# Attention: the per-step work order on TensorE comes from a fill table, with the first pass running five tiles ahead and the copy-out steps moved to match

A Trainium2 kernel in raw Bass, reviewed for correctness before it was run.

## The reference

~~~python
import numpy as np
import jax
import jax.numpy as jnp
def _softmax(x, axis=-1):
    return jax.nn.softmax(x, axis=axis)
def _gelu(x):
    return jax.nn.gelu(x, approximate=True)
def _silu(x):
    return jax.nn.silu(x)
def _sigmoid(x):
    return jax.nn.sigmoid(x)
def _layernorm(x, axis=-1, eps=1e-05):
    m = jnp.mean(x, axis=axis, keepdims=True)
    v = jnp.var(x, axis=axis, keepdims=True)
    return (x - m) / jnp.sqrt(v + eps)
def _scatter_add(tgt, idx, src, axis=0):
    return tgt.at[idx].add(src)
def _segment_sum(src, seg, n):
    return jax.ops.segment_sum(src, seg, n)
kernel_name = 'mk_xattn_seq_d2_seqx_r2_9c2c71'
def setup_inputs(seed: int=0):
    np.random.seed(seed)
    _w = jnp.asarray
    def _rec_inputs():
        import jax
        import jax.numpy as jnp
        _rk = jax.random.key(seed)
        x = -0.0002928 + 1 * jax.random.normal(jax.random.fold_in(_rk, 1), (2, 1024, 512), jnp.float32)
        _lenS = 1024 - jax.random.randint(jax.random.fold_in(_rk, 7), (2,), 0, max(1, 1024 // 4) + 1, jnp.int32)
        _lenS2 = 2048 - jax.random.randint(jax.random.fold_in(_rk, 8), (2,), 0, max(1, 2048 // 4) + 1, jnp.int32)
        _ctx_1024P = jax.random.normal(jax.random.fold_in(_rk, 11), (2, 16, 512), jnp.float32)
        _ctx_1024c = jax.random.dirichlet(jax.random.fold_in(_rk, 511), 0.3 * jnp.ones((16,), jnp.float32), (2, 2048))
        _ctx_1024t = jnp.einsum('bsk,bkd->bsd', _ctx_1024c, _ctx_1024P)
        _ctx_1024t = _ctx_1024t * jax.lax.rsqrt(jnp.mean(jnp.square(_ctx_1024t)) + 1e-12) * 0.953939
        ctx_1024 = -1.52775e-05 + 0.999936 * (_ctx_1024t + 0.3 * jax.random.normal(jax.random.fold_in(_rk, 611), (2, 2048, 512), jnp.float32))
        _validS = jnp.arange(1024)[None, :] < _lenS[:, None]
        _validS2 = jnp.arange(2048)[None, :] < _lenS2[:, None]
        _causal = jnp.tril(jnp.ones((1024, 1024), dtype=bool))
        mask_1x1xSxS_ik0 = jnp.where(jnp.broadcast_to(_validS[0:1, None, None, :], (1, 1, 1024, 1024)), 0, 1).astype(jnp.int32)
        return (x, ctx_1024, mask_1x1xSxS_ik0)
    x, ctx_1024, mask_1x1xSxS_ik0 = _rec_inputs()
    def _L0_xattn_setup():
        import jax, jax.numpy as jnp
        import numpy as np
        DIM = 512
        NUM_HEADS = 16
        HEAD_DIM = DIM // NUM_HEADS
        FF = 4 * DIM
        B, T, S = (8, 256, 2048)
        def _perceiver_layer(x, inp, Wq, bq, Wk, bk, Wv, bv, Wo, bo, W1, b1, W2, b2):
            b, t, _ = x.shape
            s = inp.shape[1]
            q = (x @ Wq + bq).reshape(b, t, NUM_HEADS, HEAD_DIM)
            k = (inp @ Wk + bk).reshape(b, s, NUM_HEADS, HEAD_DIM)
            v = (inp @ Wv + bv).reshape(b, s, NUM_HEADS, HEAD_DIM)
            attn = jnp.einsum('bthd,bshd->bhts', q, k)
            attn = jax.nn.softmax(attn / jnp.sqrt(jnp.float32(HEAD_DIM)), axis=-1)
            out = jnp.einsum('bhts,bshd->bthd', attn, v).reshape(b, t, DIM)
            attn_out = out @ Wo + bo
            x = x + attn_out
            h = jax.nn.gelu(x @ W1 + b1, approximate=True)
            x = x + (h @ W2 + b2)
            return x
        key = jax.random.key(seed)
        ks = jax.random.split(key, 14)
        sc = 1.0 / np.sqrt(DIM)
        inp = {'x': jax.random.normal(ks[0], (B, T, DIM), jnp.float32), 'inp': jax.random.normal(ks[1], (B, S, DIM), jnp.float32), 'Wq': jax.random.normal(ks[2], (DIM, DIM), jnp.float32) * sc, 'bq': jnp.zeros((DIM,), jnp.float32), 'Wk': jax.random.normal(ks[3], (DIM, DIM), jnp.float32) * sc, 'bk': jnp.zeros((DIM,), jnp.float32), 'Wv': jax.random.normal(ks[4], (DIM, DIM), jnp.float32) * sc, 'bv': jnp.zeros((DIM,), jnp.float32), 'Wo': jax.random.normal(ks[5], (DIM, DIM), jnp.float32) * sc, 'bo': jnp.zeros((DIM,), jnp.float32), 'W1': jax.random.normal(ks[6], (DIM, FF), jnp.float32) * sc, 'b1': jnp.zeros((FF,), jnp.float32), 'W2': jax.random.normal(ks[7], (FF, DIM), jnp.float32) * (1.0 / np.sqrt(FF)), 'b2': jnp.zeros((DIM,), jnp.float32)}
        return inp
    _L0_xattn_all = _L0_xattn_setup()
    _L0_xattn_in = {k: v for k, v in _L0_xattn_all.items() if k in ('Wq', 'bq', 'Wk', 'bk', 'Wv', 'bv', 'Wo', 'bo', 'W1', 'b1', 'W2', 'b2')}
    del _L0_xattn_all
    def _L1_xattn_setup():
        import jax, jax.numpy as jnp
        import numpy as np
        D_MODEL = 512
        NHEAD = 16
        D_FF = 2048
        B = 2
        S = 1024
        EPS = 1e-05
        def _mha(q_in, k_in, v_in, qw, qb, kw, kb, vw, vb, ow, ob, mask):
            b, sq, d = q_in.shape
            sk = k_in.shape[1]
            hd = d // NHEAD
            q = (q_in @ qw + qb).reshape(b, sq, NHEAD, hd).transpose(0, 2, 1, 3)
            k = (k_in @ kw + kb).reshape(b, sk, NHEAD, hd).transpose(0, 2, 1, 3)
            v = (v_in @ vw + vb).reshape(b, sk, NHEAD, hd).transpose(0, 2, 1, 3)
            scores = jnp.einsum('bhqd,bhkd->bhqk', q, k) / jnp.sqrt(jnp.float32(hd))
            if mask is not None:
                scores = jnp.where(mask == 0, jnp.float32(-1000000000.0), scores)
            attn = jax.nn.softmax(scores, axis=-1)
            out = jnp.einsum('bhqk,bhkd->bhqd', attn, v)
            out = out.transpose(0, 2, 1, 3).reshape(b, sq, d)
            return out @ ow + ob
        def _layernorm(x, g, b):
            mu = jnp.mean(x, axis=-1, keepdims=True)
            var = jnp.var(x, axis=-1, keepdims=True)
            return (x - mu) * jax.lax.rsqrt(var + EPS) * g + b
        key = jax.random.key(seed)
        ks = jax.random.split(key, 16)
        sc = 0.02
        inp = {'tgt': jax.random.normal(ks[0], (B, S, D_MODEL), jnp.float32), 'memory': jax.random.normal(ks[1], (B, S, D_MODEL), jnp.float32), 'tgt_mask': jnp.tril(jnp.ones((S, S), jnp.int32))[None, None, :, :], 'sa_qw': jax.random.normal(ks[2], (D_MODEL, D_MODEL), jnp.float32) * sc, 'sa_qb': jnp.zeros((D_MODEL,), jnp.float32), 'sa_kw': jax.random.normal(ks[3], (D_MODEL, D_MODEL), jnp.float32) * sc, 'sa_kb': jnp.zeros((D_MODEL,), jnp.float32), 'sa_vw': jax.random.normal(ks[4], (D_MODEL, D_MODEL), jnp.float32) * sc, 'sa_vb': jnp.zeros((D_MODEL,), jnp.float32), 'sa_ow': jax.random.normal(ks[5], (D_MODEL, D_MODEL), jnp.float32) * sc, 'sa_ob': jnp.zeros((D_MODEL,), jnp.float32), 'ca_qw': jax.random.normal(ks[6], (D_MODEL, D_MODEL), jnp.float32) * sc, 'ca_qb': jnp.zeros((D_MODEL,), jnp.float32), 'ca_kw': jax.random.normal(ks[7], (D_MODEL, D_MODEL), jnp.float32) * sc, 'ca_kb': jnp.zeros((D_MODEL,), jnp.float32), 'ca_vw': jax.random.normal(ks[8], (D_MODEL, D_MODEL), jnp.float32) * sc, 'ca_vb': jnp.zeros((D_MODEL,), jnp.float32), 'ca_ow': jax.random.normal(ks[9], (D_MODEL, D_MODEL), jnp.float32) * sc, 'ca_ob': jnp.zeros((D_MODEL,), jnp.float32), 'w1': jax.random.normal(ks[10], (D_MODEL, D_FF), jnp.float32) * sc, 'b1': jnp.zeros((D_FF,), jnp.float32), 'w2': jax.random.normal(ks[11], (D_FF, D_MODEL), jnp.float32) * sc, 'b2': jnp.zeros((D_MODEL,), jnp.float32), 'g1': jnp.ones((D_MODEL,), jnp.float32), 'be1': jnp.zeros((D_MODEL,), jnp.float32), 'g2': jnp.ones((D_MODEL,), jnp.float32), 'be2': jnp.zeros((D_MODEL,), jnp.float32), 'g3': jnp.ones((D_MODEL,), jnp.float32), 'be3': jnp.zeros((D_MODEL,), jnp.float32)}
        return inp
    _L1_xattn_all = _L1_xattn_setup()
    _L1_xattn_in = {k: v for k, v in _L1_xattn_all.items() if k in ('sa_qw', 'sa_qb', 'sa_kw', 'sa_kb', 'sa_vw', 'sa_vb', 'sa_ow', 'sa_ob', 'ca_qw', 'ca_qb', 'ca_kw', 'ca_kb', 'ca_vw', 'ca_vb', 'ca_ow', 'ca_ob', 'w1', 'b1', 'w2', 'b2', 'g1', 'be1', 'g2', 'be2', 'g3', 'be3')}
    del _L1_xattn_all
    return {'x': x, 'ctx_1024': ctx_1024, 'mask_1x1xSxS_ik0': mask_1x1xSxS_ik0, 'L0_xattn_Wq': _L0_xattn_in['Wq'], 'L0_xattn_bq': _L0_xattn_in['bq'], 'L0_xattn_Wk': _L0_xattn_in['Wk'], 'L0_xattn_bk': _L0_xattn_in['bk'], 'L0_xattn_Wv': _L0_xattn_in['Wv'], 'L0_xattn_bv': _L0_xattn_in['bv'], 'L0_xattn_Wo': _L0_xattn_in['Wo'], 'L0_xattn_bo': _L0_xattn_in['bo'], 'L0_xattn_W1': _L0_xattn_in['W1'], 'L0_xattn_b1': _L0_xattn_in['b1'], 'L0_xattn_W2': _L0_xattn_in['W2'], 'L0_xattn_b2': _L0_xattn_in['b2'], 'L1_xattn_sa_qw': _L1_xattn_in['sa_qw'], 'L1_xattn_sa_qb': _L1_xattn_in['sa_qb'], 'L1_xattn_sa_kw': _L1_xattn_in['sa_kw'], 'L1_xattn_sa_kb': _L1_xattn_in['sa_kb'], 'L1_xattn_sa_vw': _L1_xattn_in['sa_vw'], 'L1_xattn_sa_vb': _L1_xattn_in['sa_vb'], 'L1_xattn_sa_ow': _L1_xattn_in['sa_ow'], 'L1_xattn_sa_ob': _L1_xattn_in['sa_ob'], 'L1_xattn_ca_qw': _L1_xattn_in['ca_qw'], 'L1_xattn_ca_qb': _L1_xattn_in['ca_qb'], 'L1_xattn_ca_kw': _L1_xattn_in['ca_kw'], 'L1_xattn_ca_kb': _L1_xattn_in['ca_kb'], 'L1_xattn_ca_vw': _L1_xattn_in['ca_vw'], 'L1_xattn_ca_vb': _L1_xattn_in['ca_vb'], 'L1_xattn_ca_ow': _L1_xattn_in['ca_ow'], 'L1_xattn_ca_ob': _L1_xattn_in['ca_ob'], 'L1_xattn_w1': _L1_xattn_in['w1'], 'L1_xattn_b1': _L1_xattn_in['b1'], 'L1_xattn_w2': _L1_xattn_in['w2'], 'L1_xattn_b2': _L1_xattn_in['b2'], 'L1_xattn_g1': _L1_xattn_in['g1'], 'L1_xattn_be1': _L1_xattn_in['be1'], 'L1_xattn_g2': _L1_xattn_in['g2'], 'L1_xattn_be2': _L1_xattn_in['be2'], 'L1_xattn_g3': _L1_xattn_in['g3'], 'L1_xattn_be3': _L1_xattn_in['be3']}
def reference(x, ctx_1024, mask_1x1xSxS_ik0, L0_xattn_Wq, L0_xattn_bq, L0_xattn_Wk, L0_xattn_bk, L0_xattn_Wv, L0_xattn_bv, L0_xattn_Wo, L0_xattn_bo, L0_xattn_W1, L0_xattn_b1, L0_xattn_W2, L0_xattn_b2, L1_xattn_sa_qw, L1_xattn_sa_qb, L1_xattn_sa_kw, L1_xattn_sa_kb, L1_xattn_sa_vw, L1_xattn_sa_vb, L1_xattn_sa_ow, L1_xattn_sa_ob, L1_xattn_ca_qw, L1_xattn_ca_qb, L1_xattn_ca_kw, L1_xattn_ca_kb, L1_xattn_ca_vw, L1_xattn_ca_vb, L1_xattn_ca_ow, L1_xattn_ca_ob, L1_xattn_w1, L1_xattn_b1, L1_xattn_w2, L1_xattn_b2, L1_xattn_g1, L1_xattn_be1, L1_xattn_g2, L1_xattn_be2, L1_xattn_g3, L1_xattn_be3):
    import jax
    import jax.numpy as jnp
    def _L0_xattn_ref(x, inp, Wq, bq, Wk, bk, Wv, bv, Wo, bo, W1, b1, W2, b2):
        import jax, jax.numpy as jnp
        import numpy as np
        DIM = 512
        NUM_HEADS = 16
        HEAD_DIM = DIM // NUM_HEADS
        FF = 4 * DIM
        B, T, S = (8, 256, 2048)
        def _perceiver_layer(x, inp, Wq, bq, Wk, bk, Wv, bv, Wo, bo, W1, b1, W2, b2):
            b, t, _ = x.shape
            s = inp.shape[1]
            q = (x @ Wq + bq).reshape(b, t, NUM_HEADS, HEAD_DIM)
            k = (inp @ Wk + bk).reshape(b, s, NUM_HEADS, HEAD_DIM)
            v = (inp @ Wv + bv).reshape(b, s, NUM_HEADS, HEAD_DIM)
            attn = jnp.einsum('bthd,bshd->bhts', q, k)
            attn = jax.nn.softmax(attn / jnp.sqrt(jnp.float32(HEAD_DIM)), axis=-1)
            out = jnp.einsum('bhts,bshd->bthd', attn, v).reshape(b, t, DIM)
            attn_out = out @ Wo + bo
            x = x + attn_out
            h = jax.nn.gelu(x @ W1 + b1, approximate=True)
            x = x + (h @ W2 + b2)
            return x
        return _perceiver_layer(x, inp, Wq, bq, Wk, bk, Wv, bv, Wo, bo, W1, b1, W2, b2)
    def _L1_xattn_ref(tgt, memory, tgt_mask, sa_qw, sa_qb, sa_kw, sa_kb, sa_vw, sa_vb, sa_ow, sa_ob, ca_qw, ca_qb, ca_kw, ca_kb, ca_vw, ca_vb, ca_ow, ca_ob, w1, b1, w2, b2, g1, be1, g2, be2, g3, be3):
        import jax, jax.numpy as jnp
        import numpy as np
        D_MODEL = 512
        NHEAD = 16
        D_FF = 2048
        B = 2
        S = 1024
        EPS = 1e-05
        def _mha(q_in, k_in, v_in, qw, qb, kw, kb, vw, vb, ow, ob, mask):
            b, sq, d = q_in.shape
            sk = k_in.shape[1]
            hd = d // NHEAD
            q = (q_in @ qw + qb).reshape(b, sq, NHEAD, hd).transpose(0, 2, 1, 3)
            k = (k_in @ kw + kb).reshape(b, sk, NHEAD, hd).transpose(0, 2, 1, 3)
            v = (v_in @ vw + vb).reshape(b, sk, NHEAD, hd).transpose(0, 2, 1, 3)
            scores = jnp.einsum('bhqd,bhkd->bhqk', q, k) / jnp.sqrt(jnp.float32(hd))
            if mask is not None:
                scores = jnp.where(mask == 0, jnp.float32(-1000000000.0), scores)
            attn = jax.nn.softmax(scores, axis=-1)
            out = jnp.einsum('bhqk,bhkd->bhqd', attn, v)
            out = out.transpose(0, 2, 1, 3).reshape(b, sq, d)
            return out @ ow + ob
        def _layernorm(x, g, b):
            mu = jnp.mean(x, axis=-1, keepdims=True)
            var = jnp.var(x, axis=-1, keepdims=True)
            return (x - mu) * jax.lax.rsqrt(var + EPS) * g + b
        x = tgt + _mha(tgt, tgt, tgt, sa_qw, sa_qb, sa_kw, sa_kb, sa_vw, sa_vb, sa_ow, sa_ob, tgt_mask)
        x = _layernorm(x, g1, be1)
        x = x + _mha(x, memory, memory, ca_qw, ca_qb, ca_kw, ca_kb, ca_vw, ca_vb, ca_ow, ca_ob, None)
        x = _layernorm(x, g2, be2)
        x = x + (jax.nn.relu(x @ w1 + b1) @ w2 + b2)
        x = _layernorm(x, g3, be3)
        return x
    x = _L0_xattn_ref(x, ctx_1024, L0_xattn_Wq, L0_xattn_bq, L0_xattn_Wk, L0_xattn_bk, L0_xattn_Wv, L0_xattn_bv, L0_xattn_Wo, L0_xattn_bo, L0_xattn_W1, L0_xattn_b1, L0_xattn_W2, L0_xattn_b2)
    x = _L1_xattn_ref(x, ctx_1024, mask_1x1xSxS_ik0, L1_xattn_sa_qw, L1_xattn_sa_qb, L1_xattn_sa_kw, L1_xattn_sa_kb, L1_xattn_sa_vw, L1_xattn_sa_vb, L1_xattn_sa_ow, L1_xattn_sa_ob, L1_xattn_ca_qw, L1_xattn_ca_qb, L1_xattn_ca_kw, L1_xattn_ca_kb, L1_xattn_ca_vw, L1_xattn_ca_vb, L1_xattn_ca_ow, L1_xattn_ca_ob, L1_xattn_w1, L1_xattn_b1, L1_xattn_w2, L1_xattn_b2, L1_xattn_g1, L1_xattn_be1, L1_xattn_g2, L1_xattn_be2, L1_xattn_g3, L1_xattn_be3)
    return x
_drawn_inputs = setup_inputs
def setup_inputs(seed=0):
    import zlib
    import numpy as np
    out = dict(_drawn_inputs(seed))
    spreads = {'L0_xattn_bq': (0.0, 0.466),
     'L0_xattn_bk': (0.0, 0.8),
     'L0_xattn_bv': (0.0, 0.1),
     'L0_xattn_bo': (0.0, 0.1),
     'L0_xattn_b1': (0.0, 0.1),
     'L0_xattn_b2': (0.0, 0.1),
     'L1_xattn_sa_qb': (0.0, 0.8),
     'L1_xattn_sa_kb': (0.0, 0.8),
     'L1_xattn_sa_vb': (0.0, 0.1),
     'L1_xattn_sa_ob': (0.0, 0.1),
     'L1_xattn_ca_qb': (0.0, 0.8),
     'L1_xattn_ca_kb': (0.0, 0.8),
     'L1_xattn_ca_vb': (0.0, 0.1),
     'L1_xattn_ca_ob': (0.0, 0.1),
     'L1_xattn_b1': (0.0, 0.1),
     'L1_xattn_b2': (0.0, 0.1),
     'L1_xattn_g1': (1.0, 0.2),
     'L1_xattn_be1': (0.0, 0.1),
     'L1_xattn_g2': (1.0, 0.2),
     'L1_xattn_be2': (0.0, 0.1),
     'L1_xattn_g3': (1.0, 0.2),
     'L1_xattn_be3': (0.0, 0.1)}
    factors = {'L1_xattn_sa_qw': 2.674, 'L1_xattn_ca_qw': 7.875, 'L1_xattn_ca_kw': 7.669}
    for name, (base, spread) in spreads.items():
        noise = np.random.default_rng([zlib.crc32(name.encode()), seed]).standard_normal(out[name].shape)
        drawn = base * np.exp(spread * noise) if base else spread * noise
        out[name] = jnp.asarray(drawn.astype(out[name].dtype))
    for name, factor in factors.items():
        out[name] = (out[name] * factor).astype(out[name].dtype)
    return out
~~~

## The kernel before

This version passed the check below.

Parts that the change does not touch are left out, as marked.

~~~python
from contextlib import ExitStack
import concourse.bass as bass
from concourse import mybir
F32 = mybir.dt.float32
F32R = mybir.dt.float32r
BF16 = mybir.dt.bfloat16
I32 = mybir.dt.int32
ALU = mybir.AluOpType
ACT = mybir.ActivationFunctionType
AX = mybir.AxisListType
P = 128
D = 512
KT = D // P
HEADS = 16
HD = D // HEADS
B = 2
SQ = 1024
CH = 512
RT = CH // P
UNITS = B * HEADS
SCALE = float(HD) ** -0.5
EPS = 1e-5
NEG = -1.0e9
LOWEST = -3.0e38
def ds(start, size):
    return bass.ds(start, size)
class Core:
# ... lines 28 to 34 left out
    def sbuf(self, name, shape, dtype=F32):
        return self.stack.enter_context(self.nc.sbuf_tensor(f"{self.tag}_{name}", shape, dtype))
    def psum(self, name, shape, dtype=F32):
        return self.stack.enter_context(self.nc.psum_tensor(f"{self.tag}_{name}", shape, dtype))
    def sem(self, name):
        self.sems.append(self.nc.alloc_semaphore(f"{self.tag}_{name}"))
# ... lines 41 to 43 left out
def make_identities(nc, const):
    s_memset = nc.alloc_semaphore("id_memset")
    s_identity = nc.alloc_semaphore("id_identity")
# ... lines 47 to 58 left out
def project(nc, const, tag, src, chunks_per_batch, mats):
    CB = chunks_per_batch
    M = len(mats)
    GROUPS = 4 * M
    T_MATS = [m for m in range(M) if mats[m][0] == "T"]
    V_MATS = [m for m in range(M) if mats[m][0] == "V"]
    with ExitStack() as stack:
# ... lines 66 to 91 left out
        TG = 4 * len(T_MATS)
        block = stack.enter_context(nc.Block())
        @block.sync
        def _(sp):
            for g in range(4):
                sp.sem_inc(t_stored[g], 16)
            for v in range(len(V_MATS)):
                sp.sem_inc(v_stored[v], 16)
            for m, mat in enumerate(mats):
                sp.dma_start(w_stage[:, m], mat[1].rearrange("(k p) n -> p k n", p=P)).then_inc(w_loaded[m], 16)
                if mat[0] == "T":
                    with nc.allow_non_contiguous_dma(reason="a bias, one element per partition"):
                        sp.dma_start(b_col[:, m, :], mat[2].rearrange("(k p) -> p k", p=P)).then_inc(w_loaded[m], 16)
                else:
                    sp.dma_start(b_row[:, m, :], row_bias(mat[2])).then_inc(w_loaded[m], 16)
            def load(c):
# ... lines 108 to 111 left out
            for c in range(B * CB):
                b, j = c // CB, c % CB
                for m, mat in enumerate(mats):
                    if mat[0] == "T":
                        for g in range(4):
                            sp.wait_ge(y_done, c * GROUPS + m * 4 + g + 1 + 4)
                            for to, part in ((mat[3], t_hi), (mat[4], t_lo)):
                                sp.dma_start(to[b * D + g * P:b * D + (g + 1) * P, j * CH:(j + 1) * CH],
                                             part[:, g, :].bitcast(F32)).then_inc(t_stored[g], 16)
                    else:
                        v = V_MATS.index(m)
                        sp.wait_ge(y_done, c * GROUPS + m * 4 + 4 + 4)
# ... lines 124 to 127 left out
            if T_MATS:
                for g in range(4):
                    sp.wait_ge(t_stored[g], 16 + B * CB * len(T_MATS) * 32)
            for v in range(len(V_MATS)):
                sp.wait_ge(v_stored[v], 16 + B * CB * 16)
        @block.tensor
        def _(pe):
            with pe.Fori(0, B) as b:
                for j in range(CB):
                    c = b * CB + j
                    pe.wait_ge(x_loaded[j % 2], b * (CB // 2 * 16) + 16 * (j // 2 + 1))
                    for k in range(KT):
                        pe.wait_ge(x_done, c * KT + k + 1)
                        for r in range(RT):
                            turn = nc.tensor.transpose(ps_x[:, k % 2, r * P:(r + 1) * P],
                                                       x[:, j % 2, r, k * P:(k + 1) * P], const["ident"][:])
                        turn.then_inc(x_turned, 1)
                    pe.wait_ge(x_done, (c + 1) * KT + 2)
                    for m, mat in enumerate(mats):
                        pe.wait_ge(w_done, m + 1)
                        for g in range(4):
# ... lines 149 to 151 left out
                            for k in range(KT):
                                cols = slice(g * P, (g + 1) * P)
                                if mat[0] == "T":
                                    pairs = ((w_hi[:, m, k, cols], xT_hi[:, k, :]), (w_lo[:, m, k, cols], xT_hi[:, k, :]),
                                             (w_hi[:, m, k, cols], xT_lo[:, k, :]))
                                else:
                                    pairs = ((xT_hi[:, k, cols], w_hi[:, m, k, :]), (xT_hi[:, k, cols], w_lo[:, m, k, :]),
                                             (xT_lo[:, k, cols], w_hi[:, m, k, :]))
                                for i, (stationary, moving) in enumerate(pairs):
                                    mm = nc.tensor.matmul(out, stationary, moving, start=(k == 0 and i == 0),
                                                          stop=(k == KT - 1 and i == 2))
                            mm.then_inc(y_ready, 1)
        @block.scalar
        def _(act):
# ... lines 166 to 168 left out
            with act.Fori(0, B) as b:
                for j in range(CB):
                    c = b * CB + j
                    for k in range(KT):
                        act.wait_ge(x_turned, c * KT + k + 1)
                        nc.scalar.activation(xT_hi[:, k, :], ps_x[:, k % 2, :], ACT.Copy).then_inc(x_hi_done, 1)
                    for i, m in enumerate(T_MATS):
                        for g in range(4):
                            act.wait_ge(y_ready, c * GROUPS + m * 4 + g + 1)
                            act.wait_ge(t_stored[g], c * (len(T_MATS) * 32) + (i + 1) * 32 - 16)
                            nc.scalar.activation(t_hi[:, g, :], ps_y[:, g, :], ACT.Identity,
                                                 bias=b_col[:, m, g:g + 1]).then_inc(t_hi_done, 1)
        @block.vector
        def _(dve):
# ... lines 183 to 187 left out
            with dve.Fori(0, B) as b:
                for j in range(CB):
                    c = b * CB + j
                    for k in range(KT):
                        dve.wait_ge(x_hi_done, c * KT + k + 1)
                        nc.vector.tensor_tensor(xT_lo[:, k, :], ps_x[:, k % 2, :], xT_hi[:, k, :].bitcast(F32),
                                                ALU.subtract).then_inc(x_done, 1)
                    for m, mat in enumerate(mats):
                        for g in range(4):
                            if mat[0] == "T":
                                dve.wait_ge(t_hi_done, c * TG + T_MATS.index(m) * 4 + g + 1)
                                nc.vector.scalar_tensor_tensor(out=t_lo[:, g, :], in0=ps_y[:, g, :], scalar=b_col[:, m, g:g + 1],
                                                               in1=t_hi[:, g, :].bitcast(F32), op0=ALU.add,
                                                               op1=ALU.subtract).then_inc(y_done, 1)
                            else:
                                v = V_MATS.index(m)
                                dve.wait_ge(y_ready, c * GROUPS + m * 4 + g + 1)
                                if g == 0:
                                    dve.wait_ge(v_stored[v], 16 * (c + 1))
                                nc.vector.tensor_tensor(v_out[:, v, :, g, :], ps_y[:, g, :].rearrange("p (h d) -> p h d", h=HEADS),
                                                        b_row[:, m, :].rearrange("p (h d) -> p h d", h=HEADS),
                                                        ALU.add).then_inc(y_done, 1)
def attention(nc, const, tag, k_hi, k_lo, q_hi, q_lo, values, outT, sums, mask=None):
    S = k_hi.shape[1]
    KB = S // P
    QB = SQ // P
    HALVES = S // 1024
    NS = QB * HALVES
    SLOTS = 4
    PR = 8
    PAIRS = KB // 2
    PAIR_SLOTS = 4
    BLOCKS = KB // 4
    ROWS = 3 * HD + 3
    LEAD = 4
    AHEAD = [1] * KB
    TURN = NS - LEAD + 1
    assert sum(AHEAD) == NS and NS == KB
    LOADS = 7 * 16
    LAST = UNITS - 1
    LOOPS = UNITS // SLOTS - 1
    uses, step_uses = [], []
    for k in range(KB):
        now = [("tile", n) for n in range(sum(AHEAD[:k]), sum(AHEAD[:k + 1]))] + ([("turn", 0)] if k == TURN else [])
        step_uses.append([(len(uses) + x, use) for x, use in enumerate(now)])
        uses += now
    assert len(uses) == NS + 1 and all(kind == "tile" for kind, _ in uses[-2:])
    PROLOGUE = NS + 1 + LEAD
    with ExitStack() as stack:
        core = Core(nc, stack, tag)
        k_st = core.sbuf("k_st", [P, SLOTS, S], F32R)
        q_st = core.sbuf("q_st", [P, SLOTS, SQ], F32R)
        v_sb = core.sbuf("v_sb", [P, SLOTS, KB, HD])
        prob = core.sbuf("prob", [P, PR, SQ])
        pair = core.sbuf("pair", [P, PAIR_SLOTS, SQ])
        mx = core.sbuf("mx", [P, 2, NS])
        top = core.sbuf("top", [P, QB])
        rest = core.sbuf("rest", [P, 2, QB])
        parts = core.sbuf("parts", [P, QB, 3], BF16)
        o_odd = core.sbuf("o_odd", [P, CH])
        d_odd = core.sbuf("d_odd", [P, CH])
        o_sb = core.sbuf("o_sb", [P, 2, CH])
        d_sb = core.sbuf("d_sb", [P, 2, CH])
        if mask:
            neg = core.sbuf("neg", [P, QB, S], BF16)
            negT = core.sbuf("negT", [P, KB, SQ], BF16)
            live = core.sbuf("live", [P, SQ])
            junk = core.sbuf("junk", [P, NS, S], BF16)
            pace = core.sbuf("pace", [P, NS])
        ps_s = core.psum("ps_s", [P, 2, 2, CH])
        ps_t = core.psum("ps_t", [P, 2, CH])
        ps_o = core.psum("ps_o", [P, CH])
        ps_d = core.psum("ps_d", [P, CH])
        loaded = [core.sem(f"loaded{s}") for s in range(SLOTS)]
        mask_loaded = core.sem("mask_loaded")
        minus_ones = core.sem("minus_ones")
# ... lines 264 to 281 left out
        def stream(i, s, n):
            return i * (SLOTS * NS) + (s * NS + n)
        def exps_before(i, s, k):
            return i * (SLOTS * KB * 2) + (s * KB + k) * 2
        @block.sync
        def _(sp):
            def load(u, row, slot):
# ... lines 289 to 293 left out
                sp.dma_start(v_sb[:, slot].rearrange("p k d -> p (k d)"),
                             values[ds(u, 1)].rearrange("u p f -> (u p) f")).then_inc(loaded[slot], 16)
            def store(u, row, slot, i, s):
                sp.wait_ge(o_out, i * SLOTS + (s + 1 + 1))
                sp.wait_ge(d_out, i * SLOTS + (s + 1 + 1))
                for half in range(2):
                    queries = slice(half * CH, (half + 1) * CH)
                    sp.dma_start(outT[ds(row, HD), queries], o_sb[half * HD:(half + 1) * HD, slot % 2, :]).then_inc(
                        stored[slot % 2], 16)
                    sp.dma_start(sums[ds(u, 1), queries], d_sb[half * HD:half * HD + 1, slot % 2, :]).then_inc(
                        stored[slot % 2], 16)
            for slot in range(2):
                sp.sem_inc(stored[slot], 64)
            for slot in range(SLOTS):
                load(slot, slot * HD, slot)
                if mask and slot == 0:
                    sp.dma_start(live[:], mask[2]).then_inc(mask_loaded, 16)
                    sp.dma_start(neg[:], mask[0]).then_inc(mask_loaded, 16)
                    sp.dma_start(negT[:], mask[1]).then_inc(mask_loaded, 16)
            with sp.Fori(0, LOOPS) as i:
                for slot in range(SLOTS):
                    u_out, row_out = sp.snap(i * SLOTS + slot), sp.snap((i * SLOTS + slot) * HD)
                    u_in, row_in = sp.snap(i * SLOTS + slot + SLOTS), sp.snap((i * SLOTS + slot + SLOTS) * HD)
                    sp.wait_ge(v_done, i * (SLOTS * PAIRS) + ((slot + 1) * PAIRS + PR // 2))
                    load(u_in, row_in, slot)
                    store(u_out, row_out, slot, i, slot)
# ... lines 320 to 325 left out
        def _(pool):
# ... lines 327 to 331 left out
            def add_pairs(i, s):
                for p in range(PAIRS):
                    pool.wait_ge(exp_done, exps_before(i, s, 2 * p + 2) + 2)
                    if p % 2 == 0:
                        pool.wait_ge(d_done, i * (SLOTS * BLOCKS) + (s * BLOCKS + p // 2 + 1))
                    nc.gpsimd.tensor_tensor(pair[:, p % PAIR_SLOTS, :], prob[:, 2 * p % PR, :], prob[:, (2 * p + 1) % PR, :],
                                            ALU.add).then_inc(pair_done, 1)
            def unit(i, s):
                if mask and not (isinstance(i, int) and i * SLOTS + s + 2 > LAST):
                    wipe(i, s + 2)
                add_pairs(i, s)
            pool.sem_inc(pair_done, PR // 2)
            if mask:
                pool.wait_ge(mask_loaded, 48)
                wipe(0, 0)
                wipe(0, 1)
            unit(0, 0)
            with pool.Fori(0, LOOPS) as i:
                for s in range(1, SLOTS + 1):
                    unit(i, s)
            for s in range(1, SLOTS):
                unit(LOOPS, s)
        @block.tensor
        def _(pe):
            def first_pass(at, i, s, n):
                slot, qb, half = s % SLOTS, n // HALVES, n % HALVES
                if n == 0:
                    pe.wait_ge(loaded[slot], (i + (s // SLOTS + 1)) * LOADS)
                    if mask:
                        pe.wait_ge(q_live, i * SLOTS + (s + 1))
                for j in range(2):
                    mm = nc.tensor.matmul(ps_s[:, at, j, :], q_st[0:3 * HD, slot, qb * P:(qb + 1) * P],
                                          k_st[0:3 * HD, slot, half * 1024 + j * CH:half * 1024 + (j + 1) * CH],
                                          start=True, stop=True)
                mm.then_inc(s_ready, 1)
            def turn_maxima(at, i, s):
                pe.wait_ge(parts_done, i * SLOTS + (s + 1))
                for q in range(QB):
                    mm = nc.tensor.matmul(ps_s[0:3, at, q // 4, q % 4 * P:(q % 4 + 1) * P], parts[:, q, :],
                                          const["identb"][:], start=True, stop=True)
                mm.then_inc(row_ready, 1)
            def use_tile(i, s, x, use):
                kind, n = use
                ahead = 1 if kind == "turn" else 1 + (LEAD + n) // NS
                if isinstance(i, int) and i * SLOTS + s + ahead > LAST:
                    return
                before, period = (uses[x - 2], s) if x >= 2 else (uses[x - 2], s - 1)
                if before[0] == "turn":
                    pe.wait_ge(row_done, i * SLOTS + (period + 2))
                else:
                    number = stream(i, period + 1, LEAD + before[1] + 1)
                    pe.wait_ge(s_done, min(number, UNITS * NS) if isinstance(i, int) else number)
                at = (PROLOGUE + s * (NS + 1) + x) % 2
                if kind == "turn":
                    turn_maxima(at, i, s + 1)
                else:
                    first_pass(at, i, s + ahead, (LEAD + n) % NS)
            def second_pass(i, s, k):
                slot = s % SLOTS
                if k == 0:
                    pe.wait_ge(row_done, i * SLOTS + (s + 1))
                for j in range(2):
                    pe.wait_ge(exp_done, exps_before(i, s, k) + (j + 1))
                    mm = nc.tensor.matmul(ps_t[:, j, :], k_st[0:ROWS, slot, k * P:(k + 1) * P],
                                          q_st[0:ROWS, slot, j * CH:(j + 1) * CH], start=True, stop=not mask)
                    if mask:
                        mm = nc.tensor.matmul(ps_t[:, j, :], const["identb"][:], negT[:, k, j * CH:(j + 1) * CH],
                                              start=False, stop=True)
                    mm.then_inc(t_ready, 1)
            def four_at_once(out, operands, first, last, done):
                for tile in range(4):
                    left, right = operands[tile // 2]
                    half = tile % 2
                    mm = nc.tensor.matmul(out[tile * HD:(tile + 1) * HD, :], left, right[:, half * CH:(half + 1) * CH],
                                          start=first, stop=last)
                mm.then_inc(done, 1)
            def weigh_values(i, s, p):
                slot = s % SLOTS
                pe.wait_ge(exp_done, exps_before(i, s, 2 * p + 2) + 2)
                if p == 0:
                    pe.wait_ge(o_out, i * SLOTS + (s + 1))
                four_at_once(ps_o, [(v_sb[:, slot, k, :], prob[:, k % PR, :]) for k in (2 * p, 2 * p + 1)],
                             p == 0, p == PAIRS - 1, v_done)
            def sum_up(i, s, m):
                pe.wait_ge(pair_done, i * (SLOTS * PAIRS) + (s * PAIRS + 2 * m + 2 + PR // 2))
                if m == 0:
                    pe.wait_ge(d_out, i * SLOTS + (s + 1))
                four_at_once(ps_d, [(const["ones"][:], pair[:, p % PAIR_SLOTS, :]) for p in (2 * m, 2 * m + 1)],
                             m == 0, m == BLOCKS - 1, d_done)
            def unit(i, s, first=False):
                for k in range(KB):
                    for x, use in step_uses[k]:
                        use_tile(i, s, x, use)
                    second_pass(i, s, k)
                    if k % 2 == 0 and k > 0:
                        weigh_values(i, s, k // 2 - 1)
                    elif k % 4 == 1 and k > 1:
                        sum_up(i, s, k // 4 - 1)
                    elif k == 0 and not first:
                        weigh_values(i, s - 1, PAIRS - 1)
                    elif k == 1 and not first:
                        sum_up(i, s - 1, BLOCKS - 1)
            pe.sem_inc(v_done, PR // 2)
            pe.sem_inc(d_done, PAIR_SLOTS // 2)
            for x in range(PROLOGUE):
                if x == NS:
                    turn_maxima(x % 2, 0, 0)
                else:
                    n = x - (x > NS)
                    if x == NS + 2:
                        pe.wait_ge(row_done, 1)
                    elif x >= 2:
                        pe.wait_ge(s_done, n - 1 if x != NS + 1 else NS)
                    first_pass(x % 2, 0, n // NS, n % NS)
            pe.wait_ge(minus_ones, SLOTS)
            if mask:
                pe.wait_ge(mask_loaded, 48)
            unit(0, 0, first=True)
            with pe.Fori(0, LOOPS) as i:
                for s in range(1, SLOTS + 1):
                    unit(i, s)
            for s in range(1, SLOTS):
                unit(LOOPS, s)
            weigh_values(LOOPS, SLOTS - 1, PAIRS - 1)
            sum_up(LOOPS, SLOTS - 1, BLOCKS - 1)
        @block.scalar
        def _(act):
            def exps(i, s, k):
                if k % 2 == 0:
                    act.wait_ge(v_done, i * (SLOTS * PAIRS) + (s * PAIRS + k // 2 + 1))
                    act.wait_ge(pair_done, i * (SLOTS * PAIRS) + (s * PAIRS + k // 2 + 1))
                for j in range(2):
                    act.wait_ge(t_ready, exps_before(i, s, k) + (j + 1))
                    nc.scalar.activation(prob[:, k % PR, j * CH:(j + 1) * CH], ps_t[:, j, :], ACT.Exp,
                                         scale=SCALE).then_inc(exp_done, 1)
            def maxima(at, i, s):
                act.wait_ge(row_ready, i * SLOTS + (s + 1))
                nc.scalar.activation(q_st[3 * HD:ROWS, s % SLOTS, :], ps_s[0:3, at].rearrange("p a b -> p (a b)"),
                                     ACT.Copy).then_inc(row_done, 1)
            def odd_values(i, s):
                act.wait_ge(v_done, i * (SLOTS * PAIRS) + ((s + 1) * PAIRS + PR // 2))
                act.wait_ge(o_out, i * SLOTS + (s + 1))
                nc.scalar.activation(o_odd[0:2 * HD, :], ps_o[2 * HD:4 * HD, :], ACT.Copy).then_inc(o_half, 1)
            def odd_sums(i, s):
                act.wait_ge(d_done, i * (SLOTS * BLOCKS) + ((s + 1) * BLOCKS + PAIR_SLOTS // 2))
                act.wait_ge(d_out, i * SLOTS + (s + 1))
                nc.scalar.activation(d_odd[0:2 * HD, :], ps_d[2 * HD:4 * HD, :], ACT.Copy).then_inc(d_half, 1)
            def unit(i, s, first=False):
                for k in range(KB):
                    exps(i, s, k)
                    if k == 1 and not first:
                        odd_values(i, s - 1)
                    if k == 2 and not first:
                        odd_sums(i, s - 1)
                    if k == TURN and not (isinstance(i, int) and i * SLOTS + s + 1 > LAST):
                        at = (PROLOGUE + s * (NS + 1) + uses.index(("turn", 0))) % 2
                        maxima(at, i, s + 1)
            act.sem_inc(exp_done, 2)
            maxima(NS % 2, 0, 0)
            unit(0, 0, first=True)
            with act.Fori(0, LOOPS) as i:
                for s in range(1, SLOTS + 1):
                    unit(i, s)
            for s in range(1, SLOTS):
                unit(LOOPS, s)
            odd_values(LOOPS, SLOTS - 1)
            odd_sums(LOOPS, SLOTS - 1)
        @block.vector
        def _(dve):
            CHAIN = 5
            def tile_max(at, i, s, n):
                dve.wait_ge(s_ready, stream(i, s, n + 1))
                tile = ps_s[:, at].rearrange("p a b -> p (a b)")
                to = mx[:, s % 2, n:n + 1]
                if mask:
                    nc.vector.memset(pace[:, n:n + 1], 0.0)
                    nc.vector.tensor_tensor_reduce(out=junk[:, n, :], in0=tile, in1=neg[:, n, :], scale=1.0, scalar=LOWEST,
                                                   op0=ALU.add, op1=ALU.max, accum_out=to).then_inc(s_done, 1)
                else:
                    nc.vector.reduce_max(to, tile, AX.X).then_inc(s_done, 1)
            def split_maxima(i, s):
                at = i * (SLOTS * CHAIN) + s * CHAIN
                dve.wait_ge(s_done, stream(i, s, NS))
                halves = mx[:, s % 2].rearrange("p (q h) -> p q h", h=HALVES)
                nc.vector.tensor_tensor(top[:], halves[:, :, 0], halves[:, :, HALVES - 1], ALU.max).then_inc(top_chain, 1)
                dve.wait_ge(top_chain, at + 1)
                nc.vector.tensor_copy(parts[:, :, 0], top[:]).then_inc(top_chain, 1)
                dve.wait_ge(top_chain, at + 2)
                nc.vector.tensor_tensor(rest[:, 0], top[:], parts[:, :, 0], ALU.subtract).then_inc(top_chain, 1)
                dve.wait_ge(top_chain, at + 3)
                nc.vector.tensor_copy(parts[:, :, 1], rest[:, 0]).then_inc(top_chain, 1)
                dve.wait_ge(top_chain, at + 4)
                nc.vector.tensor_tensor(rest[:, 1], rest[:, 0], parts[:, :, 1], ALU.subtract).then_inc(top_chain, 1)
                dve.wait_ge(top_chain, at + 5)
                nc.vector.tensor_copy(parts[:, :, 2], rest[:, 1]).then_inc(parts_done, 1)
            def outputs(i, s):
                slot = s % 2
                dve.wait_ge(o_half, i * SLOTS + (s + 1))
                dve.wait_ge(stored[slot], i * (SLOTS // 2 * 64) + (s // 2 * 64 + 64))
                nc.vector.tensor_tensor(o_sb[0:2 * HD, slot, :], ps_o[0:2 * HD, :], o_odd[0:2 * HD, :], ALU.add).then_inc(o_out, 1)
            def outputs_sums(i, s):
                dve.wait_ge(d_half, i * SLOTS + (s + 1))
                nc.vector.tensor_tensor(d_sb[0:2 * HD, s % 2, :], ps_d[0:2 * HD, :], d_odd[0:2 * HD, :], ALU.add).then_inc(d_out, 1)
            def use_tile(i, s, x, use):
                kind, n = use
                ahead = 1 if kind == "turn" else 1 + (LEAD + n) // NS
                if kind == "turn" or (isinstance(i, int) and i * SLOTS + s + ahead > LAST):
                    return
                tile_max((PROLOGUE + s * (NS + 1) + x) % 2, i, s + ahead, (LEAD + n) % NS)
                if (LEAD + n) % NS == NS - 1:
                    split_maxima(i, s + ahead)
            def unit(i, s, first=False):
                for k in range(KB):
                    for x, use in step_uses[k]:
                        use_tile(i, s, x, use)
                    if k == 1 and not first:
                        outputs(i, s - 1)
                    if k == 3 and not first:
                        outputs_sums(i, s - 1)
            dve.sem_inc(o_out, 1)
            dve.sem_inc(d_out, 1)
            for slot in range(SLOTS):
                nc.vector.memset(k_st[3 * HD:ROWS, slot, :].bitcast(F32), -1.0).then_inc(minus_ones, 1)
            if mask:
                dve.wait_ge(mask_loaded, 48)
            for x in range(PROLOGUE):
                n = x - (x > NS)
                if x != NS:
                    tile_max(x % 2, 0, n // NS, n % NS)
                    if n == NS - 1:
                        split_maxima(0, 0)
            unit(0, 0, first=True)
            with dve.Fori(0, LOOPS) as i:
                for s in range(1, SLOTS + 1):
                    unit(i, s)
            for s in range(1, SLOTS):
                unit(LOOPS, s)
            outputs(LOOPS, SLOTS - 1)
            outputs_sums(LOOPS, SLOTS - 1)
class RowNorm:
    def __init__(self, nc, core, gain, shift, rows_ready, per_chunk, credit):
        self.nc, self.gain, self.shift = nc, gain, shift
        self.rows_ready, self.per_chunk, self.credit = rows_ready, per_chunk, credit
        self.g_row = core.sbuf("g_row", [P, D])
        self.s_row = core.sbuf("s_row", [P, D])
        self.stats = core.sbuf("stats", [P, RT, 6])
        self.mv = core.sbuf("mv", [P, RT, 2])
        self.eps = core.sbuf("eps", [P, 1])
        self.pace = core.sbuf("pace", [P, 8])
# ... lines 581 to 623 left out
def close_attention(nc, const, tag, oT, sums, over_sums, w, bias, residual, norm, out):
    CB = SQ // CH
    with ExitStack() as stack:
# ... lines 627 to 654 left out
        stored = [core.sem(f"stored{s}") for s in range(2)]
        row_norm = RowNorm(nc, core, *norm, y_done, RT, 8) if norm else None
        block = stack.enter_context(nc.Block())
        @block.sync
        def _(sp):
            flat = [a.rearrange("u (a f) -> (u a) f", a=P // UNITS) for a in (sums, over_sums)]
            sp.dma_start(sums_in[:, 0, :], flat[0]).then_inc(sums_loaded, 16)
            sp.dma_start(w_stage[:], w.rearrange("(k p) n -> p k n", p=P)).then_inc(w_loaded, 16)
# ... lines 663 to 683 left out
        def _(pe):
            with pe.Fori(0, B) as b:
                for j in range(CB):
# ... lines 687 to 689 left out
                    for r in range(RT):
                        pe.wait_ge(y_done, c * RT + r + 1)
                        rows = slice(r * P, (r + 1) * P)
                        for k in range(KT):
                            for i, (stationary, moving) in enumerate(((o_hi[:, j, k, rows], w_hi[:, k, :]),
                                                                      (o_hi[:, j, k, rows], w_lo[:, k, :]),
                                                                      (o_lo[:, j, k, rows], w_hi[:, k, :]))):
                                mm = nc.tensor.matmul(ps_y[:, j * RT + r, :], stationary, moving, start=(k == 0 and i == 0),
                                                      stop=(k == KT - 1 and i == 2))
                        mm.then_inc(y_ready, 1)
        @block.scalar
# ... lines 701 to 738 left out
        def _(pool):
            pool.wait_ge(b_loaded, 16)
            with pool.Fori(0, B) as b:
# ... lines 742 to 745 left out
                for j in range(CB):
                    c = b * CB + j
                    if norm:
                        row_norm.pool(pool, y[:, j], c)
                        pool.wait_ge(row_norm.done, (c + 1) * RT)
                    else:
                        pool.wait_ge(y_done, (c + 1) * RT + 8)
                    pool.dma_start(out[ds(pool.snap(c * CH), CH), :].rearrange("(r p) d -> p r d", p=P), y[:, j]).then_inc(stored[j], 16)
            for j in range(CB):
                pool.wait_ge(stored[j], B * 16)
def feed_forward(nc, const, tag, src, w1, b1, w2, b2, function, norm, out):
    CB = SQ // CH
    F = w1.shape[1]
    FT = F // P
    WP = 4
    HR = 3
    with ExitStack() as stack:
# ... lines 763 to 794 left out
        stored = [core.sem(f"stored{s}") for s in range(2)]
        row_norm = RowNorm(nc, core, *norm, y_done, RT, RT) if norm else None
        block = stack.enter_context(nc.Block())
        NP = 2 * WP
# ... lines 799 to 809 left out
        def _(sp):
# ... lines 811 to 821 left out
            for n in range(NP):
                if n >= 2:
                    sp.wait_ge(w_done, n - 1)
                at, _, _ = piece(n)
                to = w_stage[:, n % 2, :] if n < WP else w_stage[:, n % 2, :].rearrange("p (k d) -> p k d", d=D)
                sp.dma_start(to, at).then_inc(w_loaded[n % 2], 16)
            for b in range(1, B):
# ... lines 829 to 832 left out
        def _(pe):
            with pe.Fori(0, B) as b:
                for j in range(CB):
                    c = b * CB + j
                    pe.wait_ge(x_loaded[j], (b + 1) * 16)
                    for k in range(KT):
                        pe.wait_ge(x_done, c * KT + k + 1)
                        for r in range(RT):
                            turn = nc.tensor.transpose(ps_x[:, k % 2, r * P:(r + 1) * P], y[:, j, r, k * P:(k + 1) * P],
                                                       const["ident"][:])
                        turn.then_inc(x_turned, 1)
                    pe.wait_ge(x_done, (c + 1) * KT + 2)
                    def hidden(t):
# ... lines 846 to 848 left out
                        for k in range(KT):
                            for i, (stationary, moving) in enumerate(((w1_hi[:, k, cols], xT_hi[:, k, :]),
                                                                      (w1_lo[:, k, cols], xT_hi[:, k, :]),
                                                                      (w1_hi[:, k, cols], xT_lo[:, k, :]))):
                                mm = nc.tensor.matmul(ps_h[:, t % 2, :], stationary, moving, start=(k == 0 and i == 0),
                                                      stop=(k == KT - 1 and i == 2))
                        mm.then_inc(h_ready, 1)
                    def output(t):
                        pe.wait_ge(h_done, c * FT + t + 1 + 2)
                        s = hidden_slot(t)
                        for r in range(RT):
# ... lines 860 to 862 left out
                            rows = slice(r * P, (r + 1) * P)
                            for i, (stationary, moving) in enumerate(((h_hi[:, s, rows], w2_hi[:, t, :]),
                                                                      (h_hi[:, s, rows], w2_lo[:, t, :]),
                                                                      (h_lo[:, s, rows], w2_hi[:, t, :]))):
                                mm = nc.tensor.matmul(ps_y[:, r, :], stationary, moving, start=(t == 0 and i == 0),
                                                      stop=(t == FT - 1 and i == 2))
                        mm.then_inc(h_used, 1)
                    for t in range(FT):
# ... lines 871 to 929 left out
        def _(pool):
            pool.sem_inc(h_used, HR)
            pool.wait_ge(b2_loaded, 16)
            with pool.Fori(0, B) as b:
                for j in range(CB):
# ... lines 935 to 938 left out
                    if norm:
                        row_norm.pool(pool, y[:, j], c)
                        pool.wait_ge(row_norm.done, (c + 1) * RT)
                    else:
                        pool.wait_ge(y_done, (c + 1) * RT + RT)
                    pool.dma_start(out[ds(pool.snap(c * CH), CH), :].rearrange("(r p) d -> p r d", p=P), y[:, j]).then_inc(stored[j], 16)
            for j in range(CB):
                pool.wait_ge(stored[j], B * 16)
def prepare_mask(nc, const, tag, mask, neg_out, negT_out, live_out):
    T = SQ // P
    with ExitStack() as stack:
# ... lines 950 to 996 left out
        def _(pe):
# ... lines 998 to 1003 left out
            for k in range(T):
                pe.wait_ge(negT_done, k + 1)
                for t in range(T):
                    turn = nc.tensor.transpose(ps_n[:, k % 4, t * P:(t + 1) * P], neg[:, t, k * P:(k + 1) * P],
                                               const["identb"][:])
                turn.then_inc(neg_turned, 1)
        @block.scalar
        def _(act):
# ... lines 1012 to 1017 left out
_INS = ["x", "ctx_1024", "mask_1x1xSxS_ik0"] + [f"L0_xattn_{n}" for n in
# ... lines 1019 to 1021 left out
def build_program(nc, ins, out):
# ... lines 1023 to 1028 left out
    SC = ins["ctx_1024"].shape[1]
    def dram(name, shape, dtype=F32):
        return nc.dram_tensor(name, shape, dtype).ap()
# ... lines 1032 to 1040 left out
    T = SQ // P
    neg, negT = dram("neg", (P, T, SQ), BF16), dram("negT", (P, T, SQ), BF16)
    live = dram("live", (P, SQ))
    with ExitStack() as stack:
        const = {
            "ident": stack.enter_context(nc.sbuf_tensor("ident", [P, P], F32)),
            "identb": stack.enter_context(nc.sbuf_tensor("identb", [P, P], BF16)),
            "ones": stack.enter_context(nc.sbuf_tensor("ones", [P, HD], F32)),
# ... lines 1049 to 1065 left out
def kernel(**inputs):
# ... lines 1067 to 1072 left out
    for name in _INS:
        a = _np.ascontiguousarray(inputs[name])
        arrays[f"in_{name}"] = a
        aps[name] = nc.dram_tensor(f"in_{name}", a.shape, _mybir.dt.from_np(a.dtype), kind="ExternalInput").ap()
    shape = tuple(inputs["x"].shape)
    out = nc.dram_tensor("out_rows", shape, F32, kind="ExternalOutput").ap()
# ... lines 1079 to 1082 left out
~~~

## The change

The change replaces the fixed step pattern of the attention loop with a table, `FILL`, that lists what TensorE does after each `second_pass`: score tiles for later units, the turn of the row maxima, value products and sum products. Each step issues its score block first, so ScalarE can start the exponentials while TensorE works through the filler. The lead of the first pass grows from four tiles to five. The Scalar and Vector streams move `odd_sums`, `maxima`, `outputs` and `outputs_sums` to the steps where the new order makes their inputs ready.

~~~diff
--- before.py
+++ after.py
@@ -218,21 +218,26 @@
     PAIRS = KB // 2
     PAIR_SLOTS = 4
     BLOCKS = KB // 4
     ROWS = 3 * HD + 3
-    LEAD = 4
-    AHEAD = [1] * KB
-    TURN = NS - LEAD + 1
-    assert sum(AHEAD) == NS and NS == KB
+    LEAD = 5
+    FILL = [["tile", "values"], ["tile", "tile"], ["sums", "tile"], ["values"]]
+    FILL += [["tile", "values"], ["tile", "tile"], ["values", "tile"], ["sums"]] * (BLOCKS - 1)
+    FILL[KB - 4] = ["tile", "turn", "values"]
+    assert sum(fill.count("tile") for fill in FILL) == NS and NS == KB
     LOADS = 7 * 16
     LAST = UNITS - 1
     LOOPS = UNITS // SLOTS - 1
-    uses, step_uses = [], []
-    for k in range(KB):
-        now = [("tile", n) for n in range(sum(AHEAD[:k]), sum(AHEAD[:k + 1]))] + ([("turn", 0)] if k == TURN else [])
-        step_uses.append([(len(uses) + x, use) for x, use in enumerate(now)])
-        uses += now
-    assert len(uses) == NS + 1 and all(kind == "tile" for kind, _ in uses[-2:])
+    uses, steps, counts = [], [], {"tile": 0, "turn": 0, "values": -1, "sums": -1}
+    for fill in FILL:
+        steps.append([])
+        for kind in fill:
+            n = counts[kind]
+            steps[-1].append((kind, n, len(uses)))
+            counts[kind] += 1
+            if kind in ("tile", "turn"):
+                uses.append((kind, n))
+    assert uses[-2][0] == uses[-1][0] == "tile" and counts["values"] == PAIRS - 1 and counts["sums"] == BLOCKS - 1
     PROLOGUE = NS + 1 + LEAD
     with ExitStack() as stack:
         core = Core(nc, stack, tag)
         k_st = core.sbuf("k_st", [P, SLOTS, S], F32R)
@@ -369,10 +374,9 @@
                 for q in range(QB):
                     mm = nc.tensor.matmul(ps_s[0:3, at, q // 4, q % 4 * P:(q % 4 + 1) * P], parts[:, q, :],
                                           const["identb"][:], start=True, stop=True)
                 mm.then_inc(row_ready, 1)
-            def use_tile(i, s, x, use):
-                kind, n = use
+            def use_tile(i, s, kind, n, x):
                 ahead = 1 if kind == "turn" else 1 + (LEAD + n) // NS
                 if isinstance(i, int) and i * SLOTS + s + ahead > LAST:
                     return
                 before, period = (uses[x - 2], s) if x >= 2 else (uses[x - 2], s - 1)
@@ -419,19 +423,16 @@
                 four_at_once(ps_d, [(const["ones"][:], pair[:, p % PAIR_SLOTS, :]) for p in (2 * m, 2 * m + 1)],
                              m == 0, m == BLOCKS - 1, d_done)
             def unit(i, s, first=False):
                 for k in range(KB):
-                    for x, use in step_uses[k]:
-                        use_tile(i, s, x, use)
                     second_pass(i, s, k)
-                    if k % 2 == 0 and k > 0:
-                        weigh_values(i, s, k // 2 - 1)
-                    elif k % 4 == 1 and k > 1:
-                        sum_up(i, s, k // 4 - 1)
-                    elif k == 0 and not first:
-                        weigh_values(i, s - 1, PAIRS - 1)
-                    elif k == 1 and not first:
-                        sum_up(i, s - 1, BLOCKS - 1)
+                    for kind, n, x in steps[k]:
+                        if kind in ("tile", "turn"):
+                            use_tile(i, s, kind, n, x)
+                        elif kind == "values" and (n >= 0 or not first):
+                            weigh_values(i, *((s, n) if n >= 0 else (s - 1, PAIRS - 1)))
+                        elif kind == "sums" and (n >= 0 or not first):
+                            sum_up(i, *((s, n) if n >= 0 else (s - 1, BLOCKS - 1)))
             pe.sem_inc(v_done, PR // 2)
             pe.sem_inc(d_done, PAIR_SLOTS // 2)
             for x in range(PROLOGUE):
                 if x == NS:
@@ -480,11 +481,11 @@
                 for k in range(KB):
                     exps(i, s, k)
                     if k == 1 and not first:
                         odd_values(i, s - 1)
-                    if k == 2 and not first:
+                    if k == 3 and not first:
                         odd_sums(i, s - 1)
-                    if k == TURN and not (isinstance(i, int) and i * SLOTS + s + 1 > LAST):
+                    if k == KB - 4 and not (isinstance(i, int) and i * SLOTS + s + 1 > LAST):
                         at = (PROLOGUE + s * (NS + 1) + uses.index(("turn", 0))) % 2
                         maxima(at, i, s + 1)
             act.sem_inc(exp_done, 2)
             maxima(NS % 2, 0, 0)
@@ -531,24 +532,24 @@
                 nc.vector.tensor_tensor(o_sb[0:2 * HD, slot, :], ps_o[0:2 * HD, :], o_odd[0:2 * HD, :], ALU.add).then_inc(o_out, 1)
             def outputs_sums(i, s):
                 dve.wait_ge(d_half, i * SLOTS + (s + 1))
                 nc.vector.tensor_tensor(d_sb[0:2 * HD, s % 2, :], ps_d[0:2 * HD, :], d_odd[0:2 * HD, :], ALU.add).then_inc(d_out, 1)
-            def use_tile(i, s, x, use):
-                kind, n = use
-                ahead = 1 if kind == "turn" else 1 + (LEAD + n) // NS
-                if kind == "turn" or (isinstance(i, int) and i * SLOTS + s + ahead > LAST):
+            def use_tile(i, s, n, x):
+                ahead = 1 + (LEAD + n) // NS
+                if isinstance(i, int) and i * SLOTS + s + ahead > LAST:
                     return
                 tile_max((PROLOGUE + s * (NS + 1) + x) % 2, i, s + ahead, (LEAD + n) % NS)
                 if (LEAD + n) % NS == NS - 1:
                     split_maxima(i, s + ahead)
             def unit(i, s, first=False):
                 for k in range(KB):
-                    for x, use in step_uses[k]:
-                        use_tile(i, s, x, use)
-                    if k == 1 and not first:
+                    if k == 2 and not first:
                         outputs(i, s - 1)
-                    if k == 3 and not first:
+                    if k == 4 and not first:
                         outputs_sums(i, s - 1)
+                    for kind, n, x in steps[k]:
+                        if kind == "tile":
+                            use_tile(i, s, n, x)
             dve.sem_inc(o_out, 1)
             dve.sem_inc(d_out, 1)
             for slot in range(SLOTS):
                 nc.vector.memset(k_st[3 * HD:ROWS, slot, :].bitcast(F32), -1.0).then_inc(minus_ones, 1)
~~~

## The check

The check is the build for the chip, then a run in the instruction-level simulator with its race detector on. The run must end, and the outputs must be finite and agree with the reference within bounds. The ways it can end:

A. it passes
B. a data race: two accesses to the same memory (SBUF, PSUM or DRAM) that nothing orders, a PSUM bank conflict among them
C. a semaphore race: a wait that different increments can meet, or an increment or clear that is not ordered with a wait and can change what the wait sees
D. deadlock or hang: instructions wait on each other for ever, whether the build finds the cycle, the simulator stops, or the run times out
E. NaN or inf turns up in an output or on the way
F. wrong values: finite, but they differ from the reference by more than the check allows
G. a read of memory that was never written or still holds another tile's data, or an access out of bounds
H. the build refuses the kernel: no space, an operand or instruction that the hardware rules do not allow, or a check of the builder such as low-precision accumulation
I. the chip stops the program with an error

## The review, before the run

The arithmetic, tiles, operands and DMAs are unchanged. What changes is the order on PE, ACT and DVE, plus `LEAD`. The risks are a cyclic wait, a wrong wait number, or two engines disagreeing on a PSUM half.

**Table.**
- KB=8 gives `uses` = tile0–4, turn (x=5), tile5–7.
- KB=16 gives tile0–12, turn (x=13), tile13–15.
- Values run from -1 to PAIRS-2 and sums from -1 to BLOCKS-2. The calls after the last unit supply the final ones.
- The asserts hold for both sizes.

**`ps_s` halves.** PE and DVE take the same `x` from `steps`, and ACT uses `uses.index(("turn", 0))`.
- The parity is `(PROLOGUE + s*(NS+1) + x) % 2`, and four units shift it by an even amount.
- Unit 0, x=0 waits for `s_done` NS+LEAD-1. The prologue's use two back has n=NS+LEAD-2, so the count is right.
- The tile two after the turn waits `row_done` ≥ s+2, which is the maxima of unit s+1.
- In the tail, the turn of period 30 would ask for 32·NS+1, and `min(number, UNITS * NS)` caps it at a count that is reached.

**Turn.** Unit s+1's last tile is n=NS-6, at k=1 (KB=8) or k=9 (KB=16). `split_maxima` follows it, and the turn is at k=4 or k=12. ACT takes the maxima after `exps(KB-4)`, and PE issues `second_pass(KB-4)` before the turn, so there is no cycle. `parts` is rewritten only after DVE has waited on `s_ready` of tiles that PE issued after the turn.

**`ps_o`.**
- The last values of s-1 run at PE k=0, and `odd_values` follows `exps(1)`.
- DVE `outputs` at k=2 precedes tile3.
- PE values0 at k=3 waits `o_out`. Before that point PE needs only tile0 and tile1 from DVE in this period, and both precede `outputs`.

**`ps_d`.**
- The last sums of s-1 run at k=2, and `odd_sums` follows `exps(3)`.
- DVE `outputs_sums` comes before tile4, and PE sums0 at k=7 waits `d_out`.
- PE tile4 waits only for tile2. The first PE wait on tile4's maximum is at k=5, after sums(-1) was issued.

**`prob` ring.** Exp 2p waits for value pair p-4 and pair add p-4. Pair n≥1 is consumed at step 2n+2 and pair 0 at step 3, well before exp 2n+8. At KB=8, exp 6 needs pair 3 of the previous unit, which is consumed at k=0.

**`pair` ring.** Block g may be written after sum g-2. Sum m is at step 4m+7, or k=2 of the next unit for the last block. Block m needs its predecessor by step 4m. At KB=8, block 1 (exps 4 to 7) needs the previous unit's block 1, issued at k=2.

**Earlier first pass: the place of least trust.** With `LEAD = 5`, tile 0 of unit s+2 moves to k=2 at KB=8, and it waits on `loaded` and `q_live`.
- The load waits for `v_done` of unit s-2 (period s-1, k=0) and follows the store of s-3, whose outputs were made in period s-2.
- The wipe of s+2 follows Pool's adds for s-1. Their sum credit came at k=2 of period s-1.
- PE's sums(-1) precedes tile3 and already waits for those same adds.
- This can stall but cannot close a loop, provided the omitted `wipe` body waits only on its load.

**Other reuse.** `mx` alternates by unit parity, and its old half was split one period earlier. `o_sb` and `d_sb` are covered by the `stored` wait in `outputs`, which still precedes `outputs_sums`. `q_st` rows 96–98 are written by ACT for unit s+1, while the first passes read rows 0–95.

**PSUM and numerics.** Accumulation order within `ps_o` and `ps_d` is unchanged, with `start` only at p=0 or m=0. The Trainium skill's PSUM page says engines must not meet on one bank and quadrant at the same time. Every handover above has a semaphore.

**Names.** `AHEAD`, `TURN` and `step_uses` have no remaining use in the visible code.

A 0.91, B 0.02, C 0.01, D 0.03, E 0.005, F 0.01, G 0.005, H 0.005, I 0.005.

Forecast: A

## The result

The version passed the check.

## An earlier try

An earlier version of this change deadlocked:

~~~text
DeadlockException: Deadlock detected!
simulate(): machine quiescent with 54 timeline(s) still parked — deadlock:
  core 0 I-20918: parked on SemWait { wait: SyncWait { sync_type: semaphore, id: 118, ant_name: Some("attn0_v_done"), wait_mode: sem_ge_reg, wait_value: None, wait_reg: Some("SP_tmp_3007") }, receive_overhead_ns: 0 }
  core 0 I-3252: parked on SemWait { wait: SyncWait { sync_type: semaphore, id: 116, ant_name: Some("attn0_exp_done"), wait_mode: sem_ge_imm, wait_value: Some(14), wait_reg: None }, receive_overhead_ns: 8 }
  core 0 I-3634: parked on DeviceAcquire { device: Engine { engine: PE, component: WAIT_STAGE }, role: OTHER, parts: DeviceParts { mask: 65535, mode: 0 } }
  core 0 I-3634: parked on SemWait { wait: SyncWait { sync_type: semaphore, id: 112, ant_name: Some("attn0_parts_done"), wait_mode: sem_ge_imm, wait_value: Some(2), wait_reg: None }, receive_overhead_ns: 29 }
  core 0 I-3635: parked on DeviceAcquire { device: Engine { engine: PE, component: WAIT_STAGE }, role: OTHER, parts: DeviceParts { mask: 65535, mode: 0 } }
[cut]
~~~

From that version to this one:

~~~diff
--- before.py
+++ after.py
@@ -216,19 +216,19 @@
     SLOTS = 4
     PR = 8
     PAIRS = KB // 2
     PAIR_SLOTS = 4
     BLOCKS = KB // 4
     ROWS = 3 * HD + 3
     LEAD = 5
     FILL = [["tile", "values"], ["tile", "tile"], ["sums", "tile"], ["values"]]
     FILL += [["tile", "values"], ["tile", "tile"], ["values", "tile"], ["sums"]] * (BLOCKS - 1)
-    FILL[KB - 4].insert(1, "turn")
+    FILL[KB - 4] = ["tile", "turn", "values"]
     assert sum(fill.count("tile") for fill in FILL) == NS and NS == KB
     LOADS = 7 * 16
     LAST = UNITS - 1
     LOOPS = UNITS // SLOTS - 1
     uses, steps, counts = [], [], {"tile": 0, "turn": 0, "values": -1, "sums": -1}
     for fill in FILL:
         steps.append([])
         for kind in fill:
             n = counts[kind]
~~~

## Why

**The table decides it.** The earlier try differs in one line of the table. The repeated part is built as `[["tile", "values"], ...] * (BLOCKS - 1)`, and list multiplication copies references, not rows. With KB=16, `BLOCKS - 1` is 3, so `FILL[4]`, `FILL[8]` and `FILL[12]` are one list. `FILL[KB - 4].insert(1, "turn")` therefore put a turn into steps 4, 8 and 12. The assignment `FILL[KB - 4] = ["tile", "turn", "values"]` rebinds index 12 only. The remaining shared rows are harmless, because later code only reads them. With KB=8 the repeat count is 1 and both lines build the same table, so the deadlock belongs to a KB=16 attention.

**How the early turn deadlocked.**
- On PE in code order, step 4 holds tile 4 and then the turn. Tile 10 comes at step 9. With `LEAD = 5` tile 10 is score tile 15 of unit 1, its last.
- On DVE, `split_maxima` for unit 1 follows that tile, and its last instruction increments `parts_done`.
- PE at step 4 waits for DVE's increment. DVE waits on `s_ready` for a tile that PE has not reached.

**The dump agrees.** PE is parked on `attn0_parts_done` at immediate 2, which is `turn_maxima(at, 0, 1)` from `unit(0, 0)`. The `attn0_exp_done` wait for 14 fits Pool's `add_pairs` at p=2 (4·2+6). The only other waits for 14 in the shown code are on PE, at step 6, behind the turn. After `act.sem_inc(exp_done, 2)` the value 14 needs exponentials 0 to 5. PE had not issued `second_pass` for k=5, so the count stops at 12. That places the stall at step 4, not 12.

**Why the turn now holds.** It stands at step 12 (KB=16) or 4 (KB=8). Unit s+1's last tile stands before it, at step 9 or 1. `exps(KB - 4)` precedes ACT's `maxima`, and PE issues that step's `second_pass` before the turn.

**`ps_s` halves.** PE and DVE take x from the same `steps`, and ACT takes `uses.index(("turn", 0))`. Each reuse waits for the use two back:
- after a tile, `pe.wait_ge(s_done, ...)`;
- after a turn, `pe.wait_ge(row_done, i * SLOTS + (period + 2))`.

In the tail, period 30's turn would ask for 32·NS+1, which never comes. `min(number, UNITS * NS)` caps it. Without the cap PE would wait for ever (not run).

**`ps_o` and `ps_d`.** The last values and sums of unit s-1 are issued at steps 0 and 2. The new unit's first ones come at steps 3 and 7, behind `pe.wait_ge(o_out, ...)` and `pe.wait_ge(d_out, ...)`. DVE's `outputs` and `outputs_sums` come before tiles 3 and 4, and PE issues the work that those two wait for without needing the maximum of tile 3 or of a later tile.

**Not settled.** `outputs` and `outputs_sums` keep their place between the steps' tiles on DVE: after the tiles of steps 1 and 3 is the same place as before the tiles of steps 2 and 4. No run separates the new position of `odd_sums` from the old one, so whether the old one would only stall is not run. The speed gain, the error margin and the body of `wipe` are not shown. The dump is cut, so Pool as the owner of the 14 wait is inferred from the code.

## On a chip

The simulator pass leaves open whether the new order saves time on a chip; nothing shown measures it. By the skill's PSUM page, engines that meet on one bank and quadrant raise an error on the chip and mostly read wrong data, so the run there rests on the same semaphore handovers that the code shows for `ps_s`, `ps_o` and `ps_d`.

## The review in hindsight

The forecast was right. The deciding step was expanding the table by hand for both sizes ("KB=16 gives tile0–12, turn (x=13), tile13–15") and then placing the turn after the tile that feeds it: "Unit s+1's last tile is n=NS-6, at k=1 (KB=8) or k=9 (KB=16)." That is exactly the relation the earlier try broke.

There is one gap. "The asserts hold for both sizes" is true, but the asserts would also have held for the deadlocked table. They count tiles, values and sums and look at the last two uses, and nothing counts turns. The old line `assert len(uses) == NS + 1` would have failed with three turns (NS+3), and the change dropped it. The review did not mention the dropped check or the rows shared through `* (BLOCKS - 1)`.

"The place of least trust" was given to the earlier first pass and its loads. The shown runs put the weak spot in the table's construction and the place of the turn.

## What to carry to other kernels

When a schedule is generated from a table, expand it for every size in use, and compare each wait with the position, on the same in-order engine, of any item that the wait depends on through another engine. Rows repeated with list multiplication are one object, so an in-place edit changes every copy, and a size with a single copy hides it. When a change rewrites asserts, check that every kind of entry is still counted.
